# A change to a kernel

A Trainium2 kernel in raw Bass. Each change is traced through the code before it is run; then its result is given, and at the end why.

## The inputs

From the reference program:

~~~python
kernel_name = 'mk_adaln_ffn_d1_seqx_r4_66b874'
~~~

The reference program's inputs, by name, type and shape:

~~~text
x: float32 [4, 512, 512]
cond_2048: float32 [4, 512]
L0_cond_W_emb: float32 [512, 1024]
L0_cond_b_emb: float32 [1024]
L0_cond_g_norm: float32 [512]
L0_cond_W_qkv: float32 [512, 1536]
L0_cond_g_q: float32 [32]
L0_cond_g_k: float32 [32]
L0_cond_W_out: float32 [512, 512]
L0_ffn_ln1_w: float32 [512]
L0_ffn_ln2_w: float32 [512]
L0_ffn_kv_d_w: float32 [512, 128]
L0_ffn_q_d_w: float32 [512, 128]
L0_ffn_k_u_w: float32 [128, 256]
L0_ffn_v_u_w: float32 [128, 512]
L0_ffn_q_u_w: float32 [128, 256]
L0_ffn_rope_k_w: float32 [512, 256]
L0_ffn_rope_q_w: float32 [128, 256]
L0_ffn_o_w: float32 [512, 512]
L0_ffn_sh_gate: float32 [512, 256]
L0_ffn_sh_up: float32 [512, 256]
L0_ffn_sh_down: float32 [256, 512]
L0_ffn_r_gate: float32 [7, 512, 256]
L0_ffn_r_up: float32 [7, 512, 256]
L0_ffn_r_down: float32 [7, 256, 512]
L0_ffn_router_w: float32 [512, 7]
L0_ffn_router_b: float32 [7]
~~~

## The kernel

This version passes the check below. Parts that the changes do not touch are left out, as marked.

~~~python
from contextlib import ExitStack
import math
import numpy as np
import concourse.bass as bass
from concourse import mybir
F32 = mybir.dt.float32
F32R = mybir.dt.float32r
I32 = mybir.dt.int32
ALU = mybir.AluOpType
ACT = mybir.ActivationFunctionType
AX = mybir.AxisListType
P = 128
B, S, D = 4, 512, 512
NT, NC = S // P, D // P
# ... lines 15 to 18 left out
NE, NR = 8, 7
NI = INNER // P
HPG, NG = P // DH, H * DH // P
SCALE = float(DH) ** -0.5
# ... lines 23 to 30 left out
HALF = P // 2
OW = HALF + VW
STEPS_P = 2 * NT
# ... lines 34 to 52 left out
def beside_heads(k):
    i, j, after, at = k - 1, k + 1, k + 2, {}
# ... lines 55 to 109 left out
    if k == NB - 1:
        put((16,), [("upto", k)])
# ... lines 112 to 127 left out
        return ()
    q = m // STEPS_P + 3
    return (q // NPR, q % NPR),
def pair_done(M):
    m = M - (STEPS_P - 1) - LAG - 1
    return m // STEPS_P if m >= 0 and m % STEPS_P == 0 else None
IN_ORDER = list(FIRST) + [("max", 0)]
for M_ in range(NSTEPS):
    IN_ORDER += [("max", max_turn(M_))] if max_turn(M_) else []
    IN_ORDER += BESIDE[M_ // STEPS_H].get(M_ % STEPS_H, [])
IN_ORDER += AFTER
def numbered(kinds):
    return {key: n for n, key in enumerate(x for x in IN_ORDER if kinds(x))}
RING_NO = numbered(lambda x: x[0] in ("max", "x", "qk", "v", "turn", "kv_d", "q_d", "back", "turn_o", "out", "x2", "router", "upto"))
VALUE_NO = numbered(lambda x: x[0] in ("x", "turn") and x[1] < B and x[-1] != "k")
HI_NO = numbered(lambda x: x[0] in ("kv_d", "q_d", "turn_o", "x2") or x[0] in ("x", "turn") and x not in VALUE_NO)
NV = len(VALUE_NO)
NSHARED = B * NT
NROUTED = (2 * B * S - NR) // P + NR
NTILES = NSHARED + NROUTED
ROUTED = range(NSHARED, NTILES)
SPARE = P
# ... lines 150 to 156 stand in the diff
WEIGHTS_AT, SBUF_END = TILES_AT + TILES_SIZE, 229344
class Ring:
    def __init__(self, name, sem, banks, no=None):
        self.banks, self.n, self.no = banks, len(banks), no
        self.full = [sem(f"{name}_full{i}") for i in range(self.n)]
        self.free = [sem(f"{name}_free{i}") for i in range(self.n)]
    def item(self, m):
        return self.no[m] if self.no else m
    def bank(self, m):
        return self.banks[self.item(m) % self.n]
    def wait_free(self, eng, m):
        m = self.item(m)
        if m >= self.n:
            eng.wait_ge(self.free[m % self.n], m // self.n)
    def wait_full(self, eng, m):
        m = self.item(m)
        eng.wait_ge(self.full[m % self.n], m // self.n + 1)
    def wait_read(self, eng, m):
        m = self.item(m)
        eng.wait_ge(self.free[m % self.n], m // self.n + 1)
    def filled(self, ins, m):
        ins.then_inc(self.full[self.item(m) % self.n], 1)
    def cleared(self, ins, m):
        ins.then_inc(self.free[self.item(m) % self.n], 1)
def build(nc, x_d, cond_d, wemb_d, bemb_d, gnorm_d, wqkv_d, gq_d, gk_d, wout_d, ln1_d, ln2_d, kvd_d,
# ... lines 182 to 190 left out
    with ExitStack() as ctx:
        sem = lambda name: ctx.enter_context(nc.semaphore(name))
        psum = ctx.enter_context(nc.psum_tensor("psum", [P, 8, 512], F32))
        at = lambda name, where, shape, dt=F32: nc.alloc_sbuf_tensor_at(name, shape, dt, offset=where)
        class Strip:
            def __init__(self, where):
                self.where = where
            def __call__(self, name, shape, dt=F32):
                t = at(name, self.where, shape, dt)
                self.where += -(-math.prod(shape[1:]) * 4 // 32) * 32
# ... lines 201 to 206 left out
        logits = small("logits", [P, B * NT, NE])
# ... lines 208 to 214 left out
        rwh, rwl = small("rwh", [P, NC, NE], F32R), small("rwl", [P, NC, NE], F32R)
        rb = small("rb", [P, NE])
        row_of = small("row_of_slot", [P, NROUTED], I32)
        w_of = small("weight_of_slot", [P, NROUTED])
        expert_of = small("expert_of_tile", [P, NROUTED], I32)
        assert small.where <= TILES_AT
# ... lines 221 to 223 left out
        assert heads_.where == TILES_AT + TILES_SIZE
# ... lines 225 to 230 left out
        assert tiles.where == TILES_AT + TILES_SIZE
        first = Strip(WEIGHTS_AT)
        w1h, w1l = first("w1_hi", [P, NC, 3 * D], F32R), first("w1_lo", [P, NC, 3 * D], F32R)
        w1_raw = at("w1_raw", first.where - 4 * NC * 3 * D, [P, NC, 3 * D])
        o1h, o1l = first("wout_hi", [P, NC, D], F32R), first("wout_lo", [P, NC, D], F32R)
        o1_raw = at("wout_raw", first.where - 4 * NC * D, [P, NC, D])
        second = Strip(WEIGHTS_AT)
        w2h, w2l = second("w2_hi", [P, 3328], F32R), second("w2_lo", [P, 3328], F32R)
        w2_raw = at("w2_raw", second.where - 4 * 3328, [P, 3328])
# ... lines 240 to 242 left out
        o2_raw = at("wo_raw", second.where - 4 * NC * D, [P, NC, D])
        res = second("res", [P, NT, D])
        ln2row = second("ln2_row", [P, D])
        assert second.where <= first.where
        rest = Strip(first.where)
# ... lines 248 to 251 left out
        stack = rest("stack", [P, 2, NSTK, S], F32R)
        oh, ol = rest("o_hi", [P, NC, S], F32R), rest("o_lo", [P, NC, S], F32R)
        oc = rest("o_chunk", [P, 2, NT, P])
        ev = rest("o_pair", [P, 2, S])
        mrow = rest("max_rows", [P, P], F32R)
        yt = rest("yt", [P, NT, D])
        xh, xl = rest("xh", [P, NC, S], F32R), rest("xl", [P, NC, S], F32R)
        junk = rest("junk", [P, S])
        ssh = rest("ssh", [P, NT, 2 * H])
        rope = rest("rope", [P, 2, NT, RD])
        rwt = yt[:, 0, 0:NC * NE].rearrange("p (c e) -> p c e", e=NE)
        vrow = junk[:, 0:P]
        wemb = at("w_emb", rest.where - 4 * (2 * NT * RD + NT * 2 * H + S + 2 * NC * S), [P, NC, 2 * D])
        last_ = Strip(WEIGHTS_AT)
        esh, esl = last_("shared_hi", [P, NC + NI, 512], F32R), last_("shared_lo", [P, NC + NI, 512], F32R)
        es_raw = at("shared_raw", WEIGHTS_AT + 4 * (NC + NI) * 512, [P, NC + NI, 512])
        erh, erl = last_("routed_hi", [P, NR, NC + NI, 512], F32R), last_("routed_lo", [P, NR, NC + NI, 512], F32R)
        ew_size = 4 * (NC + NI) * 512
        er_lo_at = last_.where - NR * ew_size
        ew_raw = [at(f"expert{e}_raw", er_lo_at + e * ew_size, [P, NC + NI, 512]) for e in range(NR)]
        assert rest.where <= last_.where <= SBUF_END
        work = Strip(last_.where - ew_size * 2 * NR)
# ... lines 274 to 284 stand in the diff
        wsum, wtop = work("wsum", [P, 2, B * NT]), work("wtop", [P, 2, B * NT])
        count_i, tiles_i = work("count_int", [P, NE], I32), work("tiles_int", [P, NE], I32)
        ends = [work(f"tile_ends{i}", [P, 8 + NE]) for i in range(3)]
        slot = work("slot", [P, 2, B * NT])
        slot_i, part_i = work("slot_int", [P, 2, B * NT], I32), work("part_int", [P, 2, 2, B * NT], I32)
        part = work("part", [P, 2, 2, B * NT])
        ones = work("ones", [P, P])
        upto, tok1 = work("upto", [P, P]), work("token_plus_1", [P, B * NT])
        ef, rf, rtmp = work("expert_f", [P, NROUTED]), work("row_f", [P, NROUTED]), work("row_tmp", [P, NROUTED])
        assert work.where <= last_.where - ew_size * (2 * NR - 1)
        final = Strip(WEIGHTS_AT)
        sum2, sum1 = final("second_sums", [P, B, NT, D]), final("first_sums", [P, B, NT, D])
        v_ld, v2_ld = sem("vectors_loaded"), sem("small_tables_loaded")
        c_ok, r_ok, m_ok = sem("constants_ready"), sem("rounded_constants_ready"), sem("vals_and_stack_set")
        ones_ok = sem("ones_set")
        step = sem("dve_steps")
        vT, wemb_ld, mod_mm = sem("vectors_turned"), sem("w_emb_loaded"), sem("modulation_product")
        rw_ok, rw_hi, rw_lo = (sem(f"router_weights_{x}") for x in ("scaled", "hi", "lo"))
        spare_set = sem("spare_rows_set")
        w1_ld = [sem(f"w1_loaded{c}") for c in range(2)]
        w1_hi, w1_lo = sem("w1_hi_ready"), sem("w1_lo_ready")
        o1_ld, o1_id, o1_hi, o1_lo = (sem(f"wout_{x}") for x in ("loaded", "plus_identity", "hi_ready", "lo_ready"))
# ... lines 307 to 317 left out
        stack_ld, rows_ld = [sem(f"stack_loaded{i}") for i in range(4)], [sem(f"max_rows_loaded{i}") for i in range(2)]
        pv_mm = sem("pv_products")
        y1_st = sem("x1_stored")
        r_ld, acc_ok, acc_st, x2_st = sem("residuals_loaded"), sem("acc_ready"), sem("acc_stored"), sem("x2_rows_stored")
        lg_ok = sem("logits_ready")
        ring = Ring("ring", sem, (0, 1), RING_NO)
        sq = Ring("scores", sem, (2, 3, 6))
        sk = Ring("scoresT", sem, (4, 5))
        o = Ring("pv", sem, (7,))
        es_ld, es_hi, es_lo = (sem(f"shared_{x}") for x in ("loaded", "hi", "lo"))
        er_ld = [sem(f"expert{e}_loaded") for e in range(NR)]
        er_hi, er_lo, er_lo2 = (sem(f"expert_{x}") for x in ("hi", "lo_by_pool", "lo_by_dve"))
        xg_ld, y_st = ([sem(f"tile_{x}{i}") for i in range(2)] for x in ("rows_loaded", "stored"))
        xg_got, y_added = ([sem(f"tile_{x}{i}") for i in range(2)] for x in ("rows_gathered", "added"))
        t_mm, x_hi, x_lo = (sem(f"tile_{x}") for x in ("turned", "x_hi", "x_lo"))
        g_mm, g_silu, h_v = (sem(f"tile_{x}") for x in ("gate_up", "silu", "h"))
        h_mm, h_hi, h_lo = (sem(f"tile_{x}") for x in ("h_turned", "h_hi", "h_lo"))
        y_mm, y_out = sem("tile_down"), sem("tile_y")
        g_exp, g_step, g_mm_r = sem("router_exp"), sem("router_steps"), sem("router_products")
        routed, out_st = sem("slots_ready"), sem("output_stored")
        experts_known = sem("expert_of_tile_ready")
        sum2_ld, sum_ld = sem("second_sums_loaded"), [sem(f"sums_loaded{b}") for b in range(B)]
# ... lines 340 to 353 stand in the diff
        def before(key, kind):
            return sum(x[0] == kind for x in IN_ORDER[:IN_ORDER.index(key)])
        W2_D, W2_KU, W2_Q, W2_VU = 0, 2048, 2304, 2816
        W2_CUT = [(n * 512, 512) for n in range(6)] + [(3072, 256)]
        def wait_stack(eng, p):
            eng.wait_ge(stack_ld[p % 4], 96 * (p // 4 + 1))
        block = ctx.enter_context(nc.Block())
        @block.sync
        def _(sp):
            def split_no(j, g):
                return NG * j + g + 1
            def store_k(j, g):
                ring.wait_read(sp, ("turn", j, g, "k"))
                if j:
                    for a in range(2):
                        wait_stack(sp, NPR * (j - 1) + 2 * g + a)
                sp.dma_start(split_s[g][:, 2:4], split[:, 2:4, :].bitcast(F32)).then_inc(k_st, 16)
            def store_q(j, g):
                if j < B:
                    sp.wait_ge(v_lo, VALUE_NO["turn", j, g, "q"] + 1)
                else:
                    ring.wait_read(sp, ("turn", j, g, "q"))
# ... lines 376 to 423 left out
            for row, src in ((32, gq_d), (33, gk_d)):
                sp.dma_start(vrow[row:row + 1, :].rearrange("a (h d) -> a h d", d=DH),
                             src.rearrange("(a d) -> a d", a=1).unsqueeze(1).broadcast_to([1, HPG, DH])).then_inc(v_ld, 16)
# ... lines 427 to 434 left out
            sp.dma_start(rwt[:, :, 0:NR], rw_d.rearrange("(c p) e -> p c e", p=P)).then_inc(v2_ld, 16)
            sp.dma_start(rb[:, 0:NR], rb_d.rearrange("(a e) -> a e", a=1).broadcast_to([P, NR])).then_inc(v2_ld, 16)
# ... lines 437 to 447 left out
            for k in range(NB):
                i, j = k - 1, k + 1
                for m in range(STEPS_H):
                    if max_turn(k * STEPS_H + m) is not None:
                        place_rows(max_turn(k * STEPS_H + m))
                    for key in BESIDE[k].get(m - 2, ()):
# ... lines 454 to 477 left out
                    if k == B and m == 54:
                        ring.wait_full(sp, ("out", B - 1, NT - 1))
                        sp.dma_start(o2_raw[:, :, :], ow_d.rearrange("(c p) n -> p c n", p=P)).then_inc(o2_ld, 16)
                        sp.dma_start(ln2row[:, :], ln2_d.rearrange("(a n) -> a n", a=1).broadcast_to([P, D])).then_inc(o2_ld, 16)
                    if k == NB - 1 and m == 38:
                        ring.wait_full(sp, ("v", LAST, NT - 1))
                        for to, src in ((0, gate_d), (INNER, up_d)):
                            sp.dma_start(es_raw[:, 0:NC, to:to + INNER],
                                         src[0].rearrange("(c p) i -> p c i", p=P)).then_inc(es_ld, 16)
                        sp.dma_start(es_raw[:, NC:, :], down_d[0].rearrange("(c p) i -> p c i", p=P)).then_inc(es_ld, 16)
            load_residuals(LAST)
            def load_rows(i):
                if i >= 2:
                    sp.wait_ge(t_mm, i - 1)
                sp.dma_start(xg[:, i % 2, :], x2_s[i * P:(i + 1) * P, :]).then_inc(xg_ld[i % 2], 16)
            def store(i):
                sp.wait_ge(y_out, i + 1)
                sp.dma_start(acc2_s[i * P:(i + 1) * P, :], yb[:, i % 2, :]).then_inc(y_st[i % 2], 16)
            def load_expert(e):
                for at_, src in ((0, gate_d), (INNER, up_d)):
                    sp.dma_start(ew_raw[e][:, 0:NC, at_:at_ + INNER],
                                 src[1 + e].rearrange("(c p) i -> p c i", p=P)).then_inc(er_ld[e], 16)
                sp.dma_start(ew_raw[e][:, NC:, :], down_d[1 + e].rearrange("(c p) i -> p c i", p=P)).then_inc(er_ld[e], 16)
            for i in range(2):
                sp.wait_ge(x2_st, 16 * (B - 1))
                load_rows(i)
            sk.wait_full(sp, NSTEPS - 1)
# ... lines 505 to 515 stand in the diff
                    if s + 4 == 3 * NT:
# ... lines 517 to 530 stand in the diff
            for b in range(B - 1):
                sp.dma_start(sum2[:, b], by_batch(acc2_s)[b]).then_inc(sum2_ld, 16)
            sp.wait_ge(y_mm, NTILES)
            sp.dma_start(sum2[:, B - 1], by_batch(acc2_s)[B - 1]).then_inc(sum2_ld, 16)
            for q in range(2):
                sp.wait_ge(y_added[q], 16 * (NROUTED // 2))
            for b in range(B):
                sp.dma_start(sum1[:, b], by_batch(acc_s)[b]).then_inc(sum_ld[b], 16)
            for b in range(B):
                sp.wait_ge(summed, NT * (b + 1))
                sp.dma_start(out_d[b].rearrange("(t p) n -> p t n", p=P), sum1[:, b]).then_inc(out_st, 16)
            sp.wait_ge(out_st, 16 * B)
        @block.tensor
        def _(pe):
            def three(out, lhs, rhs):
                n = len(lhs)
                for i, ((ah, al), (bh, bl)) in enumerate(zip(lhs, rhs)):
                    nc.tensor.matmul(out, ah, bh, start=(i == 0), stop=False)
                    nc.tensor.matmul(out, al, bh, start=False, stop=False)
                    last = nc.tensor.matmul(out, ah, bl, start=False, stop=(i == n - 1))
                return last
            def turn(key, src):
# ... lines 553 to 574 left out
            def beside(key):
# ... lines 576 to 649 left out
                elif kind == "upto":
# ... lines 651 to 655 left out
                elif kind == "router":
                    if at_[0] == 0:
# ... lines 658 to 662 left out
                        last = three(psum[0:NE, ring.bank(key), :], [(rwh[:, c, :], rwl[:, c, :]) for c in range(NC)], chans())
                    else:
                        ring.wait_read(pe, ("router", j, 0))
                        ring.wait_free(pe, key)
                        for t in range(NT):
                            last = nc.tensor.transpose(psum[:, ring.bank(key), t * NE:(t + 1) * NE],
                                                       junk[0:NE, t * P:(t + 1) * P], ident[0:NE, 0:NE])
# ... lines 670 to 700 left out
            def pv(M):
                k, h, t = head_step(M)
                p, side = M // STEPS_P, h % 2 * HALF
# ... lines 704 to 710 left out
                nc.tensor.matmul(psum[side:side + VW, o.bank(p), lo:S], vals[k % 2][:, t, h, :], probs[:, M % NX, lo:S],
# ... lines 712 to 730 left out
            for M in range(NSTEPS + LAG):
# ... lines 732 to 740 left out
                if M < NSTEPS:
                    for key in BESIDE[M // STEPS_H].get(M % STEPS_H, ()):
# ... lines 743 to 762 left out
            def gate_up(i, half):
                q = i % 2
                if half == 0:
# ... lines 766 to 769 left out
                    if i in ROUTED:
                        r = ROUTED.index(i)
                        expert[i] = pe.value_load(expert_of[0:1, r:r + 1], min_val=0, max_val=NR - 1)
                    if i == ROUTED.start:
                        pe.wait_ge(er_lo, len(BY_POOL))
                        pe.wait_ge(er_lo2, len(BY_DVE))
# ... lines 776 to 811 left out
            def count_product():
                pe.wait_ge(g_step, STEP_COUNTED)
# ... lines 814 to 816 left out
                nc.tensor.matmul(psum[:, 0, P:P + NE], ones[:, :], counts[2][:, 7 + B * NT, :], start=True, stop=True)\
                    .then_inc(g_mm_r, 1)
            def table_product(n):
                pe.wait_ge(g_step, step_chunk(n))
                for j in range(NT):
                    last = nc.tensor.matmul(psum[:, 1, 0:PAY * NROUTED], onehot[:, n % 2, j, :],
                                            load[:, n % 2, j].rearrange("p a n -> p (a n)"),
# ... lines 824 to 833 left out
            for s in range(NTILES):
# ... lines 835 to 844 left out
                for n in TABLE_MID.get(s, ()):
# ... lines 846 to 850 left out
                for n in TABLE_LATE.get(s, ()):
# ... lines 852 to 859 left out
        def _(act):
# ... lines 861 to 980 left out
            for M in range(NSTEPS):
# ... lines 982 to 991 left out
                for key in BESIDE[k].get(m, ()):
# ... lines 993 to 997 left out
            def split_expert(e, c):
                if c == 0:
                    act.wait_ge(er_ld[e], 48)
                    if e == 0:
                        act.wait_ge(experts_known, 1)
                    if e == 2:
                        act.wait_ge(x2_st, 16 * B)
                nc.scalar.activation(erh[:, e, 2 * c:2 * c + 2, :], ew_raw[e][:, 2 * c:2 * c + 2, :],
                                     ACT.Copy).then_inc(er_hi, 1)
# ... lines 1007 to 1017 left out
            def hi_of_h(i):
# ... lines 1019 to 1022 left out
                nc.scalar.activation(hth[:, q].rearrange("p n t -> p (n t)"), psum[:, HB, q * INNER:(q + 1) * INNER],
                                     ACT.Copy).then_inc(h_hi, 1)
            def shared_out(i):
                q = i % 2
                act.wait_ge(y_mm, i + 1)
                if i >= 2:
                    act.wait_ge(y_st[q], 16 * (i // 2))
                nc.scalar.activation(yb[:, q, :], psum[:, YB, :], ACT.Copy, scale=1.0 / SCALING).then_inc(y_out, 1)
            hi_of_x(0)
            hi_of_x(1)
            beside(("turn_o", LAST, NC - 1))
            silu(0)
            for t in range(NT):
                beside(("square2", LAST, t))
            for s in range(NTILES):
                hi_of_h(s)
                if s + 2 < NTILES:
                    hi_of_x(s + 2)
                if s == X2_SLOT:
                    beside(("x2", LAST, 0))
                    beside(("x2", LAST, 1))
                if s + 1 < NTILES:
                    silu(s + 1)
# ... lines 1046 to 1060 stand in the diff
            nc.gpsimd.memset(ident[:, :], 0.0).then_inc(c_ok, 1)
            nc.gpsimd.memset(vs[:, :, 0:P], 0.0).then_inc(c_ok, 1)
            nc.gpsimd.memset(causal[:, :], 0.0).then_inc(c_ok, 1)
            nc.gpsimd.memset(below[:, :], 1.0).then_inc(c_ok, 1)
            pool.wait_ge(c_ok, 4)
            nc.gpsimd.affine_select(out=ident[:, :], in_=ident[:, :], compare_op=ALU.not_equal, fill=1.0, base=0,
                                    pattern=[[-1, P]], channel_multiplier=1).then_inc(c_ok, 1)
            nc.gpsimd.affine_select(out=vs[:, 0, 0:P], in_=vs[:, 0, 0:P], compare_op=ALU.is_ge, fill=NEG, base=0,
                                    pattern=[[1, P]], channel_multiplier=-1).then_inc(c_ok, 1)
            nc.gpsimd.affine_select(out=causal[:, S - P:], in_=causal[:, S - P:], compare_op=ALU.is_ge, fill=NEG, base=0,
                                    pattern=[[-1, P]], channel_multiplier=1).then_inc(c_ok, 1)
            nc.gpsimd.affine_select(out=below[:, :], in_=below[:, :], compare_op=ALU.is_ge, fill=0.0, base=-1,
                                    pattern=[[1, P]], channel_multiplier=-1).then_inc(c_ok, 1)
            nc.gpsimd.memset(oh[:, 0, :].bitcast(F32), 0.0).then_inc(c_ok, 1)
            pool.wait_ge(c_ok, CONSTANTS)
            def lo_of_value(key, hi, out):
                n = VALUE_NO[key]
                pool.wait_ge(v_hi, n + 1)
                nc.gpsimd.tensor_tensor(out, vs[:, n % 2, :], hi.bitcast(F32), ALU.subtract).then_inc(v_lo, 1)
            def beside(key):
                kind, j, *at_ = key
                if kind == "x" and j < B:
# ... lines 1083 to 1141 left out
            for k in range(NB):
                for m in range(STEPS_H):
                    for key in BESIDE[k].get(m, ()):
# ... lines 1145 to 1150 left out
            def split_expert(e, c):
                pool.wait_ge(er_hi, 3 * EXPERT_ORDER.index(e) + c + 1)
                nc.gpsimd.tensor_tensor(erl[:, e, 2 * c:2 * c + 2, :], ew_raw[e][:, 2 * c:2 * c + 2, :],
                                        erh[:, e, 2 * c:2 * c + 2, :].bitcast(F32), ALU.subtract).then_inc(er_lo, 1)
            def gather(i):
                r = ROUTED.index(i)
                pool.wait_ge(t_mm, i - 1)
                nc.gpsimd.indirect_dma_start(xg[:, i % 2, :], None, x2_s[:, :],
                                             bass.IndirectOffsetOnAxis(ap=row_of[:, r:r + 1], axis=0))\
                    .then_inc(xg_got[i % 2], 16)
            def scatter(i):
                r = ROUTED.index(i)
                pool.wait_ge(y_out, i + 1)
                if r == 0:
                    for q in range(2):
                        pool.wait_ge(y_st[q], 16 * (NSHARED // 2))
                if r >= 2:
                    pool.wait_ge(y_added[r % 2], 16 * (r // 2))
                if r % 2 and not to_second(r):
                    pool.wait_ge(y_added[0], 16 * (r // 2 + 1))
                nc.gpsimd.indirect_dma_start((acc2_s if to_second(r) else acc_s)[:, :],
                                             bass.IndirectOffsetOnAxis(ap=row_of[:, r:r + 1], axis=0),
                                             yb[:, i % 2, :], None, compute_op=ALU.add).then_inc(y_added[r % 2], 16)
            def get_rows():
                pool.wait_ge(routed, 1)
                pool.wait_ge(x2_st, 16 * B)
                for n in range(2):
# ... lines 1178 to 1188 stand in the diff
            for s in ROUTED:
                if s + 4 in ROUTED:
                    gather(s + 4)
                scatter(s)
        @block.vector
        def _(dve):
            class Chain:
                def __init__(self, s):
                    self.s, self.n = s, 0
                def __call__(self, ins):
                    self.n += 1
                    ins.then_inc(self.s, 1)
                    dve.wait_ge(self.s, self.n)
            V = nc.vector
            link = Chain(step)
            glink = Chain(g_step)
            def over_tokens(a, n):
                return a.unsqueeze(1).broadcast_to([P, B * NT, n])
            def over_last(a, n):
                return a.unsqueeze(2).broadcast_to([P, B * NT, n])
            def rsqrt_part(k, x, y, t, mean, eps):
                if k == 0:
# ... lines 1211 to 1232 left out
            def beside(key):
# ... lines 1234 to 1266 left out
                elif kind == "hscale":
# ... lines 1268 to 1271 left out
                    V.tensor_tensor(x, x, r.unsqueeze(3).broadcast_to([P, NT, HPG, DH]), ALU.mult).then_inc(h_sc, 1)
                elif kind == "rope":
# ... lines 1274 to 1284 left out
                    wide = lambda a, w: a.unsqueeze(1).broadcast_to([P, H, w])
# ... lines 1286 to 1299 left out
                elif kind == "back":
# ... lines 1301 to 1306 left out
                    ring.cleared(V.tensor_tensor(to, src[:, :, :, 0:DH], r.unsqueeze(3).broadcast_to([P, NT, 2, DH]),
# ... lines 1308 to 1332 left out
                elif kind == "upto":
                    ring.wait_full(dve, key)
                    bank = ring.bank(key)
                    glink(V.tensor_copy(upto[:, :], psum[:, bank, 0:P]))
                    glink(V.tensor_scalar(tok1[:, :], upto[:, 0:B * NT], float(P), 1.0, ALU.mult, ALU.add))
                    glink(V.tensor_scalar(spare1[:, :], psum[:, bank, P:P + 1], float(B * S + 1), None, ALU.add))
                    glink(V.tensor_tensor(tok1[:, :], tok1[:, :], psum[:, bank, P:P + 1].broadcast_to([P, B * NT]), ALU.add))
                    dve.sem_inc(ring.free[RING_NO[key] % 2], 1)
                    glink(V.tensor_copy(payload[:, :, :, 0], tok1[:, :].unsqueeze(1).broadcast_to([P, 2, B * NT])))
# ... lines 1342 to 1346 left out
                    assert glink.n == STEP_CONST
                elif kind == "router":
                    ring.wait_full(dve, key)
                    if at_[0] == 0:
                        ring.cleared(V.tensor_copy(junk[0:NE, :], psum[0:NE, ring.bank(key), :]), key)
                    else:
                        V.tensor_tensor(logits[:, (j - B) * NT:(j - B + 1) * NT, :],
                                        psum[:, ring.bank(key), 0:NT * NE].rearrange("p (t e) -> p t e", e=NE),
                                        rb[:, :].unsqueeze(1).broadcast_to([P, NT, NE]), ALU.add).then_inc(lg_ok, 1)
# ... lines 1356 to 1375 left out
            link(V.memset(rwt[:, :, NR:NE], 0.0))
            link(V.memset(rb[:, NR:NE], 0.0))
# ... lines 1378 to 1380 left out
            link(V.tensor_tensor(modall[:, :, :], psum[:, 3, 0:2 * NC * B].rearrange("p (m b) -> p b m", b=B),
                                 vcol[:, 16:16 + 2 * NC].unsqueeze(1).broadcast_to([P, B, 2 * NC]), ALU.add))
            link(V.scalar_tensor_tensor(out=modall[:, :, 0:NC], in0=modall[:, :, 0:NC], scalar=1.0,
                                        in1=vcol[:, 24:24 + NC].unsqueeze(1).broadcast_to([P, B, NC]),
# ... lines 1385 to 1398 left out
            for M in range(NSTEPS):
                if M + LEAD < NSTEPS:
                    maximum(M + LEAD)
                if M < NSTEPS:
                    k, m = divmod(M, STEPS_H)
                    for key in BESIDE[k].get(m, ()):
# ... lines 1405 to 1417 left out
                V.tensor_tensor(xtl[:, i % 2].rearrange("p c t -> p (c t)"), psum[:, XB[i % 2], :],
                                xth[:, i % 2].rearrange("p c t -> p (c t)").bitcast(F32), ALU.subtract).then_inc(x_lo, 1)
            def hidden(i):
                q = i % 2
                dve.wait_ge(g_silu, i + 1)
                if i >= 2:
                    dve.wait_ge(h_mm, i - 1)
                V.tensor_tensor(hv[:, q, :], psum[:, GB[q], INNER:], sg[:, q, :], ALU.mult).then_inc(h_v, 1)
            def lo_of_h(i):
                q = i % 2
                dve.wait_ge(h_hi, i + 1)
                V.tensor_tensor(htl[:, q].rearrange("p n t -> p (n t)"), psum[:, HB, q * INNER:(q + 1) * INNER],
                                hth[:, q].rearrange("p n t -> p (n t)").bitcast(F32), ALU.subtract).then_inc(h_lo, 1)
            def tile_out(i):
                q, r = i % 2, ROUTED.index(i)
                dve.wait_ge(y_mm, i + 1)
                if r < 2:
                    dve.wait_ge(y_st[q], 16 * (NSHARED // 2))
                else:
                    dve.wait_ge(y_added[q], 16 * (r // 2))
                V.tensor_scalar(yb[:, q, :], psum[:, YB, :], w_of[:, r:r + 1], None, ALU.mult).then_inc(y_out, 1)
            def take_best(k):
# ... lines 1440 to 1451 stand in the diff
                take_best(0)
                pr = prob[:, :, 0:NR]
                glink(V.scalar_tensor_tensor(out=pr, in0=top[:, 0, :, 0:NR], scalar=-2.0, in1=pr, op0=ALU.mult, op1=ALU.add))
                assert glink.n == STEP_FIRST
            def choose_second():
                take_best(1)
                glink(V.tensor_tensor(counts[0][:, 8:, 0:NR], top[:, 0, :, 0:NR], top[:, 1, :, 0:NR], ALU.add))
                at_ = 0
                for d in (1, 2, 4, 8):
                    src, at_ = counts[at_], 2 if at_ == 1 else 1
                    glink(V.tensor_tensor(counts[at_][:, 8:, :], src[:, 8:, :], src[:, 8 - d:8 - d + B * NT, :], ALU.add))
                assert glink.n == STEP_COUNTED
            def weigh_and_place():
                glink(V.tensor_tensor(wsum[:, 0, :], best[:, 0, :], best[:, 1, :], ALU.add))
                glink(V.reciprocal(wsum[:, 1, :], wsum[:, 0, :]))
                glink(V.scalar_tensor_tensor(out=wtop[:, :, :], in0=best[:, :, :], scalar=1.0 / SCALING,
                                            in1=wsum[:, 1, :].unsqueeze(1).broadcast_to([P, 2, B * NT]),
                                            op0=ALU.mult, op1=ALU.mult))
                glink(V.tensor_copy(payload[:, :, :, 1].bitcast(F32R), wtop[:, :, :]))
                glink(V.tensor_tensor(payload[:, :, :, 2], wtop[:, :, :], payload[:, :, :, 1], ALU.subtract))
                dve.wait_ge(g_mm_r, 1)
                pos = psum[:, 0, 0:P].rearrange("p (j e) -> p j e", e=NE)
                glink(V.tensor_scalar(count_i[:, :], psum[:, 0, P:P + NE], float(P - 1), None, ALU.add))
                glink(V.tensor_scalar(tiles_i[:, :], count_i[:, :], 7, None, ALU.logical_shift_right))
                glink(V.tensor_copy(ends[0][:, 8:], tiles_i[:, :]))
                at_ = 0
                for d in (1, 2, 4):
                    src, at_ = ends[at_], 2 if at_ == 1 else 1
                    glink(V.tensor_tensor(ends[at_][:, 8:], src[:, 8:], src[:, 8 - d:8 - d + NE], ALU.add))
                glink(V.scalar_tensor_tensor(out=slot_e[:, :, :], in0=over_tokens(ends[1][:, 7:7 + NE], NE), scalar=float(P),
                                            in1=pos, op0=ALU.mult, op1=ALU.add))
                assert glink.n == STEP_PLACED
            def find_slots():
                both = top[:, :, :, 0:NR]
                glink(V.tensor_tensor(both, both, slot_e[:, :, 0:NR].unsqueeze(1).broadcast_to([P, 2, B * NT, NR]), ALU.mult))
                glink(V.tensor_reduce(slot[:, :, :], both, AX.X, ALU.add))
                glink(V.tensor_copy(slot_i[:, :, :], slot[:, :, :]))
                glink(V.tensor_scalar(part_i[:, 0], slot_i[:, :, :], 7, None, ALU.logical_shift_right))
                glink(V.tensor_scalar(part_i[:, 1], slot_i[:, :, :], P - 1, None, ALU.bitwise_and))
                glink(V.tensor_copy(part[:, :, :, :], part_i[:, :, :, :]))
                assert glink.n == STEP_SLOTS
            def chunk_of(n):
                return n // B, slice(n % B * NT, n % B * NT + NT)
            def chunk_tiles(n):
                k, j = chunk_of(n)
# ... lines 1497 to 1509 stand in the diff
                dve.wait_ge(g_mm_r, 1 + CHUNKS)
                tok = psum[:, 1, 0:NROUTED]
                glink(V.tensor_scalar(rtmp[:, :], tok, 0.0, spare1[:, 0:1], ALU.is_equal, ALU.mult))
                glink(V.tensor_tensor(rf[:, :], tok, rtmp[:, :], ALU.add))
                glink(V.tensor_scalar(row_of[:, :], rf[:, :], -1.0, None, ALU.add))
                dve.sem_inc(routed, 1)
            def read_weights():
# ... lines 1517 to 1523 stand in the diff
                dve.sem_inc(experts_known, 1)
            def split_expert(e, c):
                dve.wait_ge(er_hi, 3 * EXPERT_ORDER.index(e) + c + 1)
                V.tensor_tensor(erl[:, e, 2 * c:2 * c + 2, :], ew_raw[e][:, 2 * c:2 * c + 2, :],
                                erh[:, e, 2 * c:2 * c + 2, :].bitcast(F32), ALU.subtract).then_inc(er_lo2, 1)
            lo_of_x(0)
            beside(("back", LAST, NPR - 1))
            lo_of_x(1)
            beside(("turn_o", LAST, NC - 1))
            hidden(0)
            for t in range(NT):
                beside(("out", LAST, t))
            for n in range(4):
                beside(("norm2", LAST, n))
            for s in range(NTILES):
                lo_of_h(s)
                if s == 0:
                    beside(("scale2", LAST, 0))
                    beside(("scale2", LAST, 1))
                if s + 2 < NTILES:
                    lo_of_x(s + 2)
                if s == X2_SLOT:
                    beside(("x2", LAST, 0))
# ... lines 1547 to 1552 stand in the diff
                    beside(("scale2", LAST, 2))
                    beside(("scale2", LAST, 3))
                if s in ROUTED:
                    tile_out(s)
                if s == X2_SLOT:
                    beside(("x2", LAST, 2))
                    beside(("x2", LAST, 3))
                if s == ROUTER_SLOT:
                    beside(("router", LAST, 1))
                if s == CHOOSE_SLOT:
                    choose_first()
                if s == CHOOSE_SLOT + 1:
                    choose_second()
                if s == COUNT_SLOT:
                    weigh_and_place()
                if s == COUNT_SLOT + 1:
                    find_slots()
                    chunk_tiles(0)
                if s == COUNT_SLOT + 2:
                    chunk_rows(0)
                    chunk_tiles(1)
                    chunk_rows(1)
                if s == COUNT_SLOT + 3:
                    chunk_tiles(2)
                    chunk_rows(2)
                    chunk_tiles(3)
                if s == COUNT_SLOT + 4:
                    chunk_rows(3)
                    chunk_tiles(4)
                    chunk_rows(4)
                if s == COUNT_SLOT + 5:
                    chunk_tiles(5)
                    chunk_rows(5)
                    chunk_tiles(6)
                if s == COUNT_SLOT + 6:
                    chunk_rows(6)
                    chunk_tiles(7)
                    chunk_rows(7)
                if s == READ_SLOT:
                    read_tables()
# ... lines 1593 to 1601 stand in the diff
            for b in range(B):
                dve.wait_ge(sum_ld[b], 16)
                for t in range(NT):
                    V.tensor_tensor(sum1[:, b, t, :], sum1[:, b, t, :], sum2[:, b, t, :], ALU.add).then_inc(summed, 1)
_INS = ['x', 'cond_2048', 'L0_cond_W_emb', 'L0_cond_b_emb', 'L0_cond_g_norm', 'L0_cond_W_qkv', 'L0_cond_g_q',
        'L0_cond_g_k', 'L0_cond_W_out', 'L0_ffn_ln1_w', 'L0_ffn_ln2_w', 'L0_ffn_kv_d_w', 'L0_ffn_q_d_w',
        'L0_ffn_k_u_w', 'L0_ffn_v_u_w', 'L0_ffn_q_u_w', 'L0_ffn_rope_k_w', 'L0_ffn_rope_q_w', 'L0_ffn_o_w',
        'gate', 'up', 'down', 'L0_ffn_router_w', 'L0_ffn_router_b', 'rope_cos', 'rope_sin']
def rope_tables():
    half = RD // 2
    freq = (1.0 / np.float32(10000.0) ** (np.arange(0, RD, 2, dtype=np.float32) / np.float32(RD))).astype(np.float32)
    ang = np.outer(np.arange(S, dtype=np.float32), freq).astype(np.float32)
    cos, sin = np.cos(ang), np.sin(ang)
    return (np.concatenate([cos, cos], 1).astype(np.float32), np.concatenate([-sin, sin], 1).astype(np.float32))
def kernel(**inputs):
    import concourse.bacc as bacc
    from concourse.bass_utils import run_bass_kernel_spmd as run
    data = dict(inputs)
    for name in ("gate", "up", "down"):
        shared = np.asarray(inputs[f"L0_ffn_sh_{name}"])[None]
        data[name] = np.concatenate([shared, np.asarray(inputs[f"L0_ffn_r_{name}"])], axis=0)
    data["rope_cos"], data["rope_sin"] = rope_tables()
# ... lines 1624 to 1634 left out
~~~

## The check

Each version is built for the chip and then run in the instruction-level simulator with its race detector on. The run must end, and the outputs must be finite and agree with the reference within bounds. A version can fail by a data race, a semaphore race, a deadlock, NaN or inf, wrong values, a read of memory that it has not written, or a refusal by the build. The simulator fills memory that was never written with NaN and refuses most reads of bytes that still belong to an earlier tile.

## Change 1, to the kernel above

~~~diff
--- before.py
+++ after.py
@@ -150,7 +150,7 @@
 def to_second(r):
     return r % 2 and r < NROUTED - 1
 EXPERT_ORDER = (1, 3, 2, 4, 5, 6, 0)
-BY_DVE = ((6, 2), (0, 0), (0, 1), (0, 2))
+BY_DVE = ((0, 0), (0, 1), (0, 2))
 BY_POOL = [(e, c) for e in EXPERT_ORDER for c in range(3) if (e, c) not in BY_DVE]
 PAY = 3
 SMALL_AT, TILES_AT, TILES_SIZE = 1152, 8160, 24576
@@ -274,11 +274,10 @@
         onehot = at("row_onehot", work.where, [P, 2, NT, P], F32R)
         passed = at("tile_ends_passed", work.where, [P, NROUTED, NR - 1])
         top = work("top", [P, 2, B * NT, NE])
-        prob, tied = work("router_probs", [P, B * NT, NE]), work("router_ties", [P, B * NT, NE])
-        slot_e = work("slot_by_expert", [P, B * NT, NE])
+        tied = work("router_ties", [P, B * NT, NE])
         counts = [work(f"counts{i}", [P, 8 + B * NT, NE]) for i in range(3)]
-        work.where -= 4 * (8 + B * NT) * NE
-        hit, load = work("tile_hit", [P, NT, NROUTED]), work("tile_payload", [P, 2, NT, PAY, NROUTED], F32R)
+        work.where = last_.where - ew_size * 2 * NR + 4 * 2 * NT * P
+        load = work("tile_payload", [P, 2, NT, PAY, NROUTED], F32R)
         payload = work("payload", [P, 2, B * NT, PAY])
         spare1 = work("spare_plus_1", [P, 1])
         best, low = work("best", [P, 2, B * NT]), work("lowest", [P, B * NT])
@@ -340,14 +339,18 @@
         summed = sem("sums_added")
         XB, GB, HB, YB = (4, 5), (2, 3), 6, 7
         X2_SLOT, ROUTER_SLOT, CHOOSE_SLOT, COUNT_SLOT, READ_SLOT = 1, 2, 3, 5, 12
-        STEP_CONST, STEP_FIRST, STEP_COUNTED, STEP_PLACED, STEP_SLOTS, STEP_CHUNK = 11, 19, 29, 41, 47, 3
-        HI_SLOT = ((0, 1, 0), (0, 1, 1), (0, 1, 2), (1, 3, 0), (2, 3, 1), (3, 3, 2), (4, 2, 0), (4, 2, 1), (5, 2, 2),
-                   (5, 4, 0), (6, 4, 1), (6, 4, 2), (7, 5, 0), (7, 5, 1), (8, 5, 2), (8, 6, 0), (9, 6, 1), (9, 6, 2),
-                   (13, 0, 0), (13, 0, 1), (13, 0, 2))
-        POOL_SLOT = {(1, 2): 1, (3, 0): 2, (3, 1): 2, (3, 2): 3, (2, 0): 4, (2, 1): 5, (2, 2): 6, (4, 0): 7, (4, 1): 8,
-                     (4, 2): 9, (5, 0): 10, (5, 1): 11, (5, 2): 12, (6, 0): 13, (6, 1): 14}
+        STEP_CONST, STEP_FIRST, STEP_COUNTED, STEP_PLACED, STEP_SLOTS, STEP_CHUNK = 11, 20, 30, 42, 48, 3
+        HI_EARLY = {0: ((1, 0), (1, 1)), 1: ((3, 0),), 2: ((3, 1),), 3: ((3, 2),), 4: ((2, 0),), 5: ((2, 2),), 6: ((4, 1),),
+                    7: ((5, 0),), 8: ((5, 2),), 9: ((6, 1),), 13: ((0, 1),)}
+        HI_LATE = {0: ((1, 2),), 4: ((2, 1),), 5: ((4, 0),), 6: ((4, 2),), 7: ((5, 1),), 8: ((6, 0),), 9: ((6, 2),),
+                   12: ((0, 0),), 13: ((0, 2),)}
         TABLE_MID, TABLE_LATE = {8: (0,), 9: (2,), 10: (3,), 11: (5,), 12: (6, 7)}, {8: (1,), 10: (4,)}
         CHUNKS = 2 * B
+        side = psum[:, 0, :]
+        hit = side[:, 0:NT * NROUTED].rearrange("p (j n) -> p j n", n=NROUTED)
+        upto_p = side[:, 160:160 + P]
+        prob = side[:, 288:288 + B * NT * NE].rearrange("p (j e) -> p j e", e=NE)
+        slot_e = side[:, 288:288 + B * NT * NE].rearrange("p (j e) -> p j e", e=NE)
         def step_chunk(n):
             return STEP_SLOTS + (n + 1) * STEP_CHUNK
         CONSTANTS, MEMORY = 9, 4
@@ -505,11 +508,9 @@
             for i in range(2, 4):
                 load_rows(i)
             load_expert(1)
-            load_expert(0)
             ring.wait_full(sp, ("out", LAST, NT - 1))
             load_expert(3)
             store_acc(LAST)
-            load_expert(2)
             store_x2(LAST)
             for s in range(NSHARED):
                 if s + 4 < NSHARED:
@@ -517,14 +518,18 @@
                         sp.wait_ge(x2_st, 16 * B)
                     load_rows(s + 4)
                 store(s)
-                if s == 1:
+                if s == 0:
+                    load_expert(2)
+                if s == 2:
                     sp.wait_ge(acc_st, 16 * B)
                     load_expert(4)
-                if s == 3:
+                if s == 4:
                     sp.wait_ge(lg_ok, B)
                     load_expert(5)
-                if s == 4:
+                if s == 6:
                     load_expert(6)
+                if s == 8:
+                    load_expert(0)
             last2 = max(r for r in range(NROUTED) if to_second(r))
             sp.wait_ge(y_added[1], 16 * (last2 // 2 + 1))
             sp.wait_ge(y_mm, NSHARED)
@@ -1046,15 +1051,14 @@
                 if s == X2_SLOT:
                     beside(("x2", LAST, 2))
                     beside(("x2", LAST, 3))
-                pieces = [(e, c) for at_, e, c in HI_SLOT if s == at_]
-                for e, c in pieces[:1]:
+                for e, c in HI_EARLY.get(s, ()):
                     split_expert(e, c)
                 if s < NSHARED:
                     shared_out(s)
                 if s == CHOOSE_SLOT - 1:
                     act.wait_ge(lg_ok, B)
                     nc.scalar.activation(tied[:, :, :], logits[:, :, :], ACT.Exp, scale=-1.0).then_inc(g_exp, 1)
-                for e, c in pieces[1:]:
+                for e, c in HI_LATE.get(s, ()):
                     split_expert(e, c)
         @block.gpsimd
         def _(pool):
@@ -1178,11 +1182,12 @@
                     gather(ROUTED.start + n)
             pool.wait_ge(h_n, NT * B)
             for e, c in BY_POOL:
-                if (e, c) in POOL_SLOT:
-                    pool.wait_ge(h_hi, POOL_SLOT[e, c] + 1)
-                if (e, c) == (6, 0):
-                    get_rows()
+                if (e, c) in ((3, 2), (2, 0)):
+                    pool.wait_ge(h_hi, {(3, 2): 4, (2, 0): 5}[e, c] + 1)
+                if (e, c) == (2, 1):
+                    pool.wait_ge(g_step, STEP_PLACED)
                 split_expert(e, c)
+            get_rows()
             pool.wait_ge(acc_st, 16 * B)
             for n in range(2, 4):
                 gather(ROUTED.start + n)
@@ -1440,12 +1445,13 @@
                 pr, ti = prob[:, :, 0:NR], tied[:, :, 0:NR]
                 glink(V.tensor_reduce(best[:, k, :], pr, AX.X, ALU.max))
                 glink(V.tensor_tensor(ti, pr, over_last(best[:, k, :], NR), ALU.is_equal))
-                glink(V.scalar_tensor_tensor(out=ti, in0=over_tokens(upto[:, 0:NR], NR), scalar=-float(NR), in1=ti,
+                glink(V.scalar_tensor_tensor(out=ti, in0=over_tokens(upto_p[:, 0:NR], NR), scalar=-float(NR), in1=ti,
                                             op0=ALU.add, op1=ALU.mult))
                 glink(V.tensor_reduce(low[:, :], ti, AX.X, ALU.min))
-                glink(V.scalar_tensor_tensor(out=top[:, k, :, 0:NR], in0=over_tokens(upto[:, 0:NR], NR), scalar=-float(NR),
+                glink(V.scalar_tensor_tensor(out=top[:, k, :, 0:NR], in0=over_tokens(upto_p[:, 0:NR], NR), scalar=-float(NR),
                                             in1=over_last(low[:, :], NR), op0=ALU.add, op1=ALU.is_equal))
             def choose_first():
+                glink(V.tensor_copy(upto_p, upto[:, :]))
                 dve.wait_ge(g_exp, 1)
                 glink(V.tensor_scalar(tied[:, :, :], tied[:, :, :], 1.0, None, ALU.add))
                 glink(V.reciprocal(prob[:, :, :], tied[:, :, :]))
@@ -1497,13 +1503,13 @@
                 if n >= 2:
                     dve.wait_ge(g_mm_r, n)
                 assert glink.n == step_chunk(n - 1)
-                glink(V.tensor_tensor(hit[:, :, :], upto[:, 0:NROUTED].unsqueeze(1).broadcast_to([P, NT, NROUTED]),
+                glink(V.tensor_tensor(hit[:, :, :], upto_p[:, 0:NROUTED].unsqueeze(1).broadcast_to([P, NT, NROUTED]),
                                       part[:, 0, k, j].unsqueeze(2).broadcast_to([P, NT, NROUTED]), ALU.is_equal))
                 glink(V.tensor_tensor(load[:, n % 2, :, :, :], hit[:, :, :].unsqueeze(2).broadcast_to([P, NT, PAY, NROUTED]),
                                       payload[:, k, j, :].unsqueeze(3).broadcast_to([P, NT, PAY, NROUTED]), ALU.mult))
             def chunk_rows(n):
                 k, j = chunk_of(n)
-                glink(V.tensor_tensor(onehot[:, n % 2, :, :], upto[:, :].unsqueeze(1).broadcast_to([P, NT, P]),
+                glink(V.tensor_tensor(onehot[:, n % 2, :, :], upto_p.unsqueeze(1).broadcast_to([P, NT, P]),
                                       part[:, 1, k, j].unsqueeze(2).broadcast_to([P, NT, P]), ALU.is_equal))
                 assert glink.n == step_chunk(n)
             def read_tables():
@@ -1517,7 +1523,7 @@
                 glink(V.tensor_copy(w_of[:, :], psum[:, 1, NROUTED:2 * NROUTED]))
                 glink(V.tensor_tensor(w_of[:, :], psum[:, 1, 2 * NROUTED:3 * NROUTED], w_of[:, :], ALU.add))
             def find_experts():
-                glink(V.tensor_tensor(passed[:, :, :], upto[:, 0:NROUTED].unsqueeze(2).broadcast_to([P, NROUTED, NR - 1]),
+                glink(V.tensor_tensor(passed[:, :, :], upto_p[:, 0:NROUTED].unsqueeze(2).broadcast_to([P, NROUTED, NR - 1]),
                                       ends[1][:, 8:8 + NR - 1].unsqueeze(1).broadcast_to([P, NROUTED, NR - 1]), ALU.is_ge))
                 glink(V.tensor_reduce(ef[:, :], passed[:, :, :], AX.X, ALU.add))
                 glink(V.tensor_copy(expert_of[:, :], ef[:, :]))
@@ -1547,6 +1553,8 @@
                     beside(("x2", LAST, 1))
                 if s == ROUTER_SLOT:
                     beside(("router", LAST, 0))
+                if s == READ_SLOT + 1:
+                    split_expert(0, 0)
                 if s + 1 < NTILES:
                     hidden(s + 1)
                 if s == 0:
@@ -1593,9 +1601,6 @@
                     read_weights()
                     find_experts()
                 if s == READ_SLOT + 1:
-                    split_expert(6, 2)
-                    split_expert(0, 0)
-                if s == READ_SLOT + 2:
                     split_expert(0, 1)
                     split_expert(0, 2)
             dve.wait_ge(sum2_ld, 16 * B)
~~~

### Trace

1. Hunks in diff order.
- `BY_DVE` loses (6,2), so `BY_POOL` grows to 18 pieces and DVE keeps 3.
- The `work` strip loses `prob`, `slot_e` and `hit`, and `load` is pinned 4096 bytes past its start.
- Step constants rise by one. `HI_SLOT` becomes `HI_EARLY`/`HI_LATE`, and `POOL_SLOT` goes. `hit`, `upto_p`, `prob` and `slot_e` become views of PSUM bank 0.
- SP: experts 0, 2, 4, 5 and 6 are loaded later.
- ACT: the split loops use the two new tables.
- Pool: fewer waits, one wait on `g_step`, and `get_rows()` after all splits.
- DVE: a copy into `upto_p` is added, and the readers of `upto` move to it.
- DVE: `split_expert(0, 0)` goes before `hidden(14)`, (0,1) and (0,2) stay at slot 13, and (6,2) is removed.

2. Sizes. B*NT = 16, NE = 8, NROUTED = 4089//128 + 7 = 38, NTILES = 54. Three two-row pieces per expert give NC+NI = 6 and `ew_size` = 12288. `work` lies in `erh[0]`. New offsets: `top` 0..1024, `tied` 1024..1536, `counts` 1536..3840, `load` 4096..7744 (2*4*3*38*4 = 3648), `payload` to 8128. The rest adds 3072, giving 11200, under 12288. The strip shrank by 608.

3. `onehot` covers 0..4096 and now also covers `counts[2]` at 3072..3840. Can `chunk_rows(1)` overwrite it while PE reads it? `dve.wait_ge(g_mm_r, 1)` in `weigh_and_place` follows the count product. `top` is last read in `find_slots`, whose links are waited for before `chunk_rows(0)`. This is ordered.

4. The constants set with "upto" include tables whose writing lines (1342 to 1346) are left out. `counts[0]` moved from offset 2560 to 1536. WEIGHTS_AT = 32736, so `erh[0]` starts at 57312 and `w2l` spans 46048..59360. `counts[0]` starts at 58848, which is `w2l` column 3200, inside the W2_VU columns 2816..3327. Can a memset at k = NB-1, m = 16 strike a weight still being read? Those columns serve only "v". `pv` of the last batch's first head reads `vals[k % 2][:, t, h, :]`, so all of `v(LAST)` must be produced near that batch's start. DVE first does `ring.wait_full(dve, key)` for "upto", and the Trainium skill's TensorE page says matmuls start and complete in program order. If "v" precedes "upto" on PE, it is ordered; the exact placing is in left-out lines. The printed use of `vals` supports it, with a small doubt left.

5. PSUM columns of bank 0: `hit` 0..152, `upto_p` 160..288, `prob`/`slot_e` 288..416. The count product writes 0..136. `hit` overwrites `pos` only after `slot_e`, `count_i` and their links are done. `slot_e` replaces `prob` after `choose_second` has read it. No live range is overwritten.

6. The Trainium skill's PSUM page allows VectorE only one tensor input from PSUM. Each instruction in turn:
- `take_best`: `pr` with SBUF `best`; `upto_p` with SBUF `ti`; `upto_p` with SBUF `low`.
- The correction of `pr`: SBUF `top` with `pr`.
- `slot_e`: SBUF `ends[1]` with PSUM `pos`.
- `find_slots`: SBUF `top` with `slot_e`.
- `hit`: `upto_p` with SBUF `part`. `load`: `hit` with SBUF `payload`.
- `onehot` and `passed`: `upto_p` with SBUF.
One PSUM input each, and the PSUM outputs are 4-byte. Pool touches none of the views. Legal.

7. Does the count product's `start=True` destroy `upto_p`? On that same PSUM page it clears bits over the bank, not data. `upto_p` is written before and read after as plain data; its values survive.

8. Can PE or ACT hit bank 0 at the same time as DVE? The ring uses banks 0 and 1. `choose_first` at slot 3 follows `beside(("router", LAST, 1))` at slot 2, where DVE waits for the last ring item. PE had waited with `ring.wait_read(pe, ("router", j, 0))`. ACT's ring readings feed the router product before that. Later tile banks are 2 to 7, and table products use bank 1. The count product waits `g_step >= STEP_COUNTED` = 30; after link 30, DVE runs five SBUF-only links, then waits `g_mm_r`. No collision.

9. Is `upto_p` written before use? `glink(V.tensor_copy(upto_p, upto[:, :]))` opens `choose_first`, and glink waits. The SBUF `upto` is unchanged since "upto". `reciprocal` fills all of `prob`, and the slot step fills all of `slot_e`.

10. Link counts: 11 + 1 copy + 2 + 5 + 1 = 20. Then 5 + 1 + 4 gives 30. Then 5 + 3 + 3 + 1 gives 42. Then 6 gives 48. Every constant matches, and `step_chunk` follows.

11. ACT order against `3*EXPERT_ORDER.index(e)+c+1`: slot 0 gives (1,0),(1,1),(1,2); slots 1 to 3 give (3,0..2); slot 4 (2,0),(2,1); slot 5 (2,2),(4,0); slot 6 (4,1),(4,2); slot 7 (5,0),(5,1); slot 8 (5,2),(6,0); slot 9 (6,1),(6,2); slot 12 (0,0); slot 13 (0,1),(0,2). There are 21 in the right order. Only (1,1) and (0,0) really move.

12. (0,0) at slot 12 writes `erh[0]`, which holds the work tables. ACT waits `experts_known`, raised after `find_experts` at DVE slot 12. `g_mm_r` 9 had already closed PE's reads of `onehot` and `load`. Is there a cycle? Before that wait ACT has issued `hi_of_x(14)`, `silu(13)` and `shared_out(12)`. DVE needs `g_silu` 14, and PE's tables 6 and 7, whose `g_step` comes from DVE slot 11. Nothing asks for a later ACT piece.

13. DVE `split_expert(0, 0)` at slot 13 waits `er_hi` 19, issued by ACT at slot 12. (0,1) is early in ACT slot 13. (0,2) follows `shared_out(13)`, which needs `y_mm` 14; `lo_of_h(13)` came first on DVE. `er_lo2` reaches 3 = len(BY_DVE). No cycle.

14. SP loads: expert 2 after `store(0)`, for ACT slot 4; 4 after `store(2)`, for slot 5; 5 after `store(4)`, for slot 7; 6 after `store(6)`, for late slot 8; 0 after `store(8)`, for slot 12. Each store needs `y_out` from an ACT slot before the consumer. Expert 5 waits `lg_ok` B, raised at DVE slot 2. No load moves earlier, so older data in those bytes gets more time. Each raw buffer is written before its splits via `er_ld[e]` 48.

15. Pool: did the dropped `h_hi` waits guard memory? `split_expert` waits its own `er_hi`, which follows the load of those same bytes, so the data edge remains. The new wait `g_step >= 42` is met at DVE slot 5, which needs nothing from these splits. `er_lo` reaches 18. `get_rows` then waits `routed`, `x2_st` and `t_mm` 15 and 16, all from shared tiles. Gathers for tiles 18 and 19 wait for tiles 16 and 17 turned, whose rows are already requested. No loop forms.

16. Nothing found fails. The riskiest new access is the set of PSUM views beside the count product, closed by `pe.wait_ge(g_step, STEP_COUNTED)` and `dve.wait_ge(g_mm_r, 1)`. The remaining doubt is `counts[0]` over the old V-up weights in step 4, a possible race only if "v" were late. The forecast is a pass.

Verdict before the run: it passes the check (chance of passing: 86 in 100).

### Result

The version passed the check. It also gave the right result on a Trainium2 chip.

## Why change 1 passed

A near version failed with a data race:

~~~text
RaceCondition: Single-core race (core 0)
WRITE(row_onehot_128) without proper synchronization with prior op READ(tile_payload_135) which is PE instruction #4407, but this WRITE is only synchronized with PE instructions through #4388.
Prior Instruction I-8262 :  PE Matmult wait:S[router_steps]>=51 out=[dt.float32@psum_set+512:[[4096, 128], [1, 114]]] in=[dt.float32r@tile_payload_135_set:[[912, 128], [1, 114]], dt.float32r@row_onehot_128_set:[[1024, 128], [1, 128]]] start_tensor_calc=True stop_tensor_calc=False tile_size=(128, 128) tile_position=(0, 0) 
[cut]
~~~

From that version to this one:

~~~diff
--- before.py
+++ after.py
@@ -277,4 +277,5 @@
         tied = work("router_ties", [P, B * NT, NE])
         counts = [work(f"counts{i}", [P, 8 + B * NT, NE]) for i in range(3)]
+        work.where = last_.where - ew_size * 2 * NR + 4 * 2 * NT * P
         load = work("tile_payload", [P, 2, NT, PAY, NROUTED], F32R)
         payload = work("payload", [P, 2, B * NT, PAY])
~~~

The tightest spot is the SBUF boundary between two tables PE reads while DVE builds the next chunk. `onehot` sits at the strip's start and fills 2*4*128*4 = 4096 bytes. After the removals `top`, `tied` and `counts` end at 3840. The added `work.where = last_.where - ew_size * 2 * NR + 4 * 2 * NT * P` moves `load` to 4096, where `onehot` ends.

Without that line `load` starts at 3840, so its first half shares bytes 3840..4096 with the second half of `onehot`. `chunk_rows(1)` writes that half, yet only chunks with `if n >= 2:` wait on `g_mm_r`; nothing holds it behind table product 0. The message matches: a `row_onehot` write against a PE Matmult reading `tile_payload`, waiting `router_steps` >= 51, which is `step_chunk(0)` = 48 + 3. The deciding rule, from the code and the message, is that bytes an unfinished PE read still uses may not be rewritten without a wait.

The kernel before the change was protected by layout: its strip reached 4096 after the 768-byte step back, and `hit` (608 bytes) put `load` at 4704.

The new PSUM views hold because each instruction takes one PSUM tensor input, as the Trainium skill's PSUM page requires, and the count product is fenced by `STEP_COUNTED` and `dve.wait_ge(g_mm_r, 1)`.

The trace in hindsight. The forecast was right. Step 2 supplies the deciding numbers, `load` at 4096..7744, and step 3 gives "`onehot` covers 0..4096", but neither tests that pair or says what the pinned offset prevents; step 16 names the PSUM views as the main risk instead. Steps 5 to 9 close those views soundly.

Step 1 is false in "(0,1) and (0,2) stay at slot 13": on DVE they stood under the removed `if s == READ_SLOT + 2:`, which is slot 14, and the change moves them to slot 13. Step 13 traces them at their new place, so the forecast does not suffer.

Step 11 is false in "Only (1,1) and (0,0) really move": (0,1) also moves, from after `shared_out(13)` to before it. Its order of 21 pieces is right.

Step 4 rested on left-out lines for the `counts[0]` setting and the placing of "v"; the pass settles this for the simulator, and the chip run gave the right result.

To carry over. When tables are removed from a strip that a fixed-offset buffer overlays, recompute where the next double-buffered table starts against the end of that overlay, and check which early chunks write without waiting for PE.
